# A change to a kernel

A Trainium2 kernel in Tile for eight cores. Each change is traced through the code before it is run; then its result is given, and at the end why.

## The reference

~~~python
import numpy as np
import jax
import jax.numpy as jnp
def _softmax(x, axis=-1):
    return jax.nn.softmax(x, axis=axis)
def _gelu(x):
    return jax.nn.gelu(x, approximate=True)
def _silu(x):
    return jax.nn.silu(x)
def _sigmoid(x):
    return jax.nn.sigmoid(x)
def _layernorm(x, axis=-1, eps=1e-5):
    m = jnp.mean(x, axis=axis, keepdims=True)
    v = jnp.var(x, axis=axis, keepdims=True)
    return (x - m) / jnp.sqrt(v + eps)
def _scatter_add(tgt, idx, src, axis=0):
    return tgt.at[idx].add(src)
def _segment_sum(src, seg, n):
    return jax.ops.segment_sum(src, seg, n)
kernel_name = 'mk_conv_seq_d2_conv_nchw512_da11cf'
def setup_float32(seed: int = 0):
    np.random.seed(seed)
    _w = jnp.asarray
    def _rec_inputs():
        import jax
        import jax.numpy as jnp
        _gk = jax.random.key(0)
        x = -0.0002928 + 1 * jax.random.normal(jax.random.fold_in(_gk, 1), (8, 512, 32, 32), jnp.float32)
        return x
    x = _rec_inputs()
    def _L0_conv_setup():
        import jax, jax.numpy as jnp
        import numpy as np
        import math
        C = 512
        NUM_HEADS = 8
        HEAD_DIM = C // NUM_HEADS
        GROUPS = 8
        EPS = 1e-05
        key = jax.random.key(0)
        ks = jax.random.split(key, 7)
        B, H, W = (8, 32, 32)
        x = jax.random.normal(ks[0], (B, C, H, W), dtype=jnp.float32)
        gn_scale = jax.random.normal(ks[1], (C,), dtype=jnp.float32) * 0.02 + 1.0
        gn_bias = jax.random.normal(ks[2], (C,), dtype=jnp.float32) * 0.02
        qkv_w = jax.random.normal(ks[3], (3 * C, C), dtype=jnp.float32) / math.sqrt(C)
        qkv_b = jax.random.normal(ks[4], (3 * C,), dtype=jnp.float32) * 0.02
        proj_w = jax.random.normal(ks[5], (C, C), dtype=jnp.float32) / math.sqrt(C)
        proj_b = jax.random.normal(ks[6], (C,), dtype=jnp.float32) * 0.02
        return {'x': x, 'gn_scale': gn_scale, 'gn_bias': gn_bias, 'qkv_w': qkv_w, 'qkv_b': qkv_b, 'proj_w': proj_w, 'proj_b': proj_b}
    _L0_conv_all = _L0_conv_setup()
    _L0_conv_in = {k: v for k, v in _L0_conv_all.items() if k in ('gn_scale', 'gn_bias', 'qkv_w', 'qkv_b', 'proj_w', 'proj_b', )}
    del _L0_conv_all
    def _L1_conv_setup():
        import jax, jax.numpy as jnp
        import numpy as np
        NUM_HEADS = 8
        NUM_GROUPS = 32
        EPS = 1e-05
        key = jax.random.key(0)
        ks = jax.random.split(key, 7)
        B, C, H, W = (8, 512, 32, 32)
        x = jax.random.normal(ks[0], (B, C, H, W), dtype=jnp.float32)
        gn_w = jnp.ones((C,), dtype=jnp.float32)
        gn_b = jnp.zeros((C,), dtype=jnp.float32)
        qkv_w = jax.random.normal(ks[1], (3 * C, C), dtype=jnp.float32) * (1.0 / np.sqrt(C))
        qkv_b = jnp.zeros((3 * C,), dtype=jnp.float32)
        proj_w = jax.random.normal(ks[2], (C, C), dtype=jnp.float32) * (1.0 / np.sqrt(C))
        proj_b = jnp.zeros((C,), dtype=jnp.float32)
        return {'x': x, 'gn_w': gn_w, 'gn_b': gn_b, 'qkv_w': qkv_w, 'qkv_b': qkv_b, 'proj_w': proj_w, 'proj_b': proj_b}
    _L1_conv_all = _L1_conv_setup()
    _L1_conv_in = {k: v for k, v in _L1_conv_all.items() if k in ('gn_w', 'gn_b', 'qkv_w', 'qkv_b', 'proj_w', 'proj_b', )}
    del _L1_conv_all
    return {
        "x": x,
        "L0_conv_gn_scale": _L0_conv_in["gn_scale"],
        "L0_conv_gn_bias": _L0_conv_in["gn_bias"],
        "L0_conv_qkv_w": _L0_conv_in["qkv_w"],
        "L0_conv_qkv_b": _L0_conv_in["qkv_b"],
        "L0_conv_proj_w": _L0_conv_in["proj_w"],
        "L0_conv_proj_b": _L0_conv_in["proj_b"],
        "L1_conv_gn_w": _L1_conv_in["gn_w"],
        "L1_conv_gn_b": _L1_conv_in["gn_b"],
        "L1_conv_qkv_w": _L1_conv_in["qkv_w"],
        "L1_conv_qkv_b": _L1_conv_in["qkv_b"],
        "L1_conv_proj_w": _L1_conv_in["proj_w"],
        "L1_conv_proj_b": _L1_conv_in["proj_b"],
    }
def reference_float32(x, L0_conv_gn_scale, L0_conv_gn_bias, L0_conv_qkv_w, L0_conv_qkv_b, L0_conv_proj_w, L0_conv_proj_b, L1_conv_gn_w, L1_conv_gn_b, L1_conv_qkv_w, L1_conv_qkv_b, L1_conv_proj_w, L1_conv_proj_b):
    import jax
    import jax.numpy as jnp
    def _L0_conv_ref(x, gn_scale, gn_bias, qkv_w, qkv_b, proj_w, proj_b):
        import jax, jax.numpy as jnp
        import numpy as np
        import math
        C = 512
        NUM_HEADS = 8
        HEAD_DIM = C // NUM_HEADS
        GROUPS = 8
        EPS = 1e-05
        B, C_, H, W = x.shape
        N = H * W
        residual = x
        xg = x.reshape(B, GROUPS, C_ // GROUPS * H * W)
        mean = xg.mean(axis=-1, keepdims=True)
        var = xg.var(axis=-1, keepdims=True)
        xn = ((xg - mean) * jax.lax.rsqrt(var + EPS)).reshape(B, C_, H, W)
        xn = xn * gn_scale[None, :, None, None] + gn_bias[None, :, None, None]
        xt = xn.reshape(B, C_, N)
        qkv = jnp.einsum('oc,bcn->bon', qkv_w, xt) + qkv_b[None, :, None]
        q, k, v = jnp.split(qkv, 3, axis=1)
        q = q.reshape(B, NUM_HEADS, HEAD_DIM, N)
        k = k.reshape(B, NUM_HEADS, HEAD_DIM, N)
        v = v.reshape(B, NUM_HEADS, HEAD_DIM, N)
        scale = 1.0 / math.sqrt(HEAD_DIM)
        attn = jnp.einsum('bhdi,bhdj->bhij', q, k) * scale
        attn = jax.nn.softmax(attn, axis=-1)
        out = jnp.einsum('bhij,bhdj->bhdi', attn, v)
        out = out.reshape(B, C_, N)
        out = jnp.einsum('oc,bcn->bon', proj_w, out) + proj_b[None, :, None]
        return out.reshape(B, C_, H, W) + residual
    def _L1_conv_ref(x, gn_w, gn_b, qkv_w, qkv_b, proj_w, proj_b):
        import jax, jax.numpy as jnp
        import numpy as np
        NUM_HEADS = 8
        NUM_GROUPS = 32
        EPS = 1e-05
        B, C, H, W = x.shape
        G = NUM_GROUPS
        hd = C // NUM_HEADS
        scale = hd ** (-0.5)
        xg = x.reshape(B, G, C // G, H, W)
        mean = xg.mean(axis=(2, 3, 4), keepdims=True)
        var = xg.var(axis=(2, 3, 4), keepdims=True)
        xn = ((xg - mean) * jax.lax.rsqrt(var + EPS)).reshape(B, C, H, W)
        xn = xn * gn_w[None, :, None, None] + gn_b[None, :, None, None]
        qkv = jnp.einsum('bchw,oc->bohw', xn, qkv_w) + qkv_b[None, :, None, None]
        qkv = qkv.reshape(B, 3, NUM_HEADS, hd, H * W).transpose(1, 0, 2, 4, 3)
        q, k, v = (qkv[0], qkv[1], qkv[2])
        attn = jax.nn.softmax(jnp.einsum('bhqd,bhkd->bhqk', q, k) * scale, axis=-1)
        out = jnp.einsum('bhqk,bhkd->bhqd', attn, v)
        out = out.transpose(0, 1, 3, 2).reshape(B, C, H, W)
        out = jnp.einsum('bchw,oc->bohw', out, proj_w) + proj_b[None, :, None, None]
        return out + x
    def _gn(v, G=32, eps=1e-5):
        B_, C_, H_, W_ = v.shape
        g = v.reshape(B_, G, C_ // G, H_, W_)
        m = jnp.mean(g, axis=(2, 3, 4), keepdims=True)
        s = jnp.var(g, axis=(2, 3, 4), keepdims=True)
        return ((g - m) / jnp.sqrt(s + eps)).reshape(v.shape)
    def _ln_c(v, eps=1e-6):
        m = jnp.mean(v, axis=1, keepdims=True)
        s = jnp.var(v, axis=1, keepdims=True)
        return (v - m) / jnp.sqrt(s + eps)
    def _ln_t(v, eps=1e-5):
        m = jnp.mean(v, axis=-1, keepdims=True)
        s = jnp.var(v, axis=-1, keepdims=True)
        return (v - m) / jnp.sqrt(s + eps)
    def _to_tokens(v):
        B_, C_, H_, W_ = v.shape
        return v.reshape(B_, C_, H_ * W_).transpose(0, 2, 1)
    def _from_tokens(t, like):
        B_, C_, H_, W_ = like.shape
        return t.transpose(0, 2, 1).reshape(B_, C_, H_, W_)
    x = _L0_conv_ref(x, L0_conv_gn_scale, L0_conv_gn_bias, L0_conv_qkv_w, L0_conv_qkv_b, L0_conv_proj_w, L0_conv_proj_b)
    x = _L1_conv_ref(x, L1_conv_gn_w, L1_conv_gn_b, L1_conv_qkv_w, L1_conv_qkv_b, L1_conv_proj_w, L1_conv_proj_b)
    return x
def setup_inputs():
    return {k: jnp.asarray(v).astype(jnp.bfloat16) for k, v in setup_float32(0).items()}
def reference(**inputs):
    out = reference_float32(**{k: v.astype(jnp.float32) for k, v in inputs.items()})
    return jax.tree.map(lambda v: v.astype(jnp.bfloat16), out)
~~~

## The kernel

This version passes the check below.

~~~python
from concourse import bass, mybir
from concourse.libnrt import get_dma_mask_from_physical, logical_to_physical_core_id
from concourse.masks import make_identity
F32 = mybir.dt.float32
BF = mybir.dt.bfloat16
ACT = mybir.ActivationFunctionType
ALU = mybir.AluOpType
ET = mybir.EngineType
GROUPS8 = [list(range(8))]
def input_shard_spec():
    return {"x": (("core_a", "core_b", "hbm"), None, None, None)}
def kernel(tc, ins, outs):
    nc = tc.nc
    out = outs[0]
    lay = [
        dict(g=ins["L0_conv_gn_scale"], b=ins["L0_conv_gn_bias"], qw=ins["L0_conv_qkv_w"], qb=ins["L0_conv_qkv_b"],
             pw=ins["L0_conv_proj_w"], pb=ins["L0_conv_proj_b"], gs=64),
        dict(g=ins["L1_conv_gn_w"], b=ins["L1_conv_gn_b"], qw=ins["L1_conv_qkv_w"], qb=ins["L1_conv_qkv_b"],
             pw=ins["L1_conv_proj_w"], pb=ins["L1_conv_proj_b"], gs=16),
    ]
    x_in = ins["x"].rearrange("b (t p) h w -> (b t) p (h w)", p=128)
    ov = out.rearrange("b (t p) h w -> p b t (h w)", p=128)
    with (
        tc.sbuf_pool(name="const", bufs=1) as cp,
        tc.sbuf_pool(name="work", bufs=2) as wp,
        tc.psum_pool(name="ps", bufs=2) as ps,
        tc.psum_pool(name="pav", bufs=1) as pav,
        tc.psum_pool(name="pmm", bufs=3) as pmm,
        tc.manual_schedule(engines={ET.PE, ET.Activation, ET.Pool, ET.SP}),
    ):
        xs = [cp.tile([128, 1024], BF, name=f"x{t}") for t in range(4)]
        vrow = [cp.tile([24, 128], BF, name=f"vrow{l}") for l in range(2)]
        def vload(l):
            for k, off, n in (("g", 0, 4), ("b", 4, 4), ("qb", 12, 12), ("pb", 8, 4)):
                nc.gpsimd.dma_start(out=vrow[l][off:off + n, :], in_=lay[l][k].rearrange("(n p) -> n p", p=128))
        wq = [cp.tile([128, 4, 1536], BF, name=f"wq{l}") for l in range(2)]
        wpj = [cp.tile([128, 4, 512], BF, name=f"wp{l}") for l in range(2)]
        def wload(l, r0, n):
            nc.sync.dma_start_transpose(out=wq[l][:, :, r0:r0 + n], in_=lay[l]["qw"][r0:r0 + n, :])
        for t in range(4):
            (nc.sync if t % 2 == 0 else nc.scalar).dma_start(out=xs[t][:], in_=x_in[t])
        vload(0)
        wload(0, 512, 128)
        wload(0, 0, 128)
        wload(0, 1024, 256)
        wload(0, 640, 384)
        wload(0, 128, 384)
        wload(0, 1280, 256)
        nc.sync.dma_start_transpose(out=wpj[0][:], in_=lay[0]["pw"][:, :])
        wload(1, 512, 512)
        wload(1, 0, 512)
        wload(1, 1024, 512)
        nc.sync.dma_start_transpose(out=wpj[1][:], in_=lay[1]["pw"][:, :])
        wz = cp.tile([128, 256], BF, name="wz")
        nc.vector.memset(wz[:], 0.0)
        mh = cp.tile([128, 4], F32, name="mh")
        nc.vector.memset(mh[:], -0.5)
        c8 = cp.tile([128, 4, 2], F32, name="c8")
        nc.vector.memset(c8[:], 0.0)
        nc.vector.memset(c8[:, :, 1:2], 1e-5)
        ident = cp.tile([128, 128], BF, name="ident")
        make_identity(nc, ident[:])
        gm = []
        for l in range(2):
            gs = lay[l]["gs"]
            m = cp.tile([128, 128], F32, name=f"gm{l}")
            nc.gpsimd.memset(m[:], 1.0 / gs)
            mv = m[:].rearrange("p (g s) -> p g s", s=gs)
            nc.gpsimd.affine_select(out=mv, in_=mv, pattern=[[-gs, 128 // gs], [0, gs]], compare_op=ALU.is_ge, fill=0.0,
                                    base=0, channel_multiplier=1)
            nc.gpsimd.affine_select(out=mv, in_=mv, pattern=[[gs, 128 // gs], [0, gs]], compare_op=ALU.is_ge, fill=0.0,
                                    base=gs - 1, channel_multiplier=-1)
            gm.append(m)
        gms = cp.tile([128, 128], F32, name="gms")
        nc.vector.tensor_scalar(out=gms[:], in0=gm[1][:], scalar1=1.0 / 1024, scalar2=None, op0=ALU.mult)
        vtl = [cp.tile([128, 8, 65], BF, name=f"v{j}") for j in range(8)]
        for j in range(8):
            nc.gpsimd.memset(vtl[j][:, :, 64:65], 1.0)
        vload(1)
        vec = [cp.tile([128, 24], F32, name=f"vec{l}") for l in range(2)]
        vecb = [cp.tile([128, 24], BF, name=f"vecb{l}") for l in range(2)]
        def vec_setup(l):
            tpv = pmm.tile([128, 24], BF, tag="mm", name=f"tpv{l}")
            nc.tensor.transpose(out=tpv[:], in_=vrow[l][:], identity=ident[0:24, 0:24])
            nc.vector.tensor_copy(vec[l][:], tpv[:])
            nc.vector.tensor_copy(vecb[l][:], vec[l][:])
        def warm(k, pool=pmm, tag="mm"):
            w = pool.tile([128, 256], F32, tag=tag, name="warm")
            for _ in range(k):
                nc.tensor.matmul(w[:], lhsT=wz[:, 0:128], rhs=wz[:], start=True, stop=True)
        xn = [cp.tile([128, 1024], BF, name=f"xn{t}") for t in range(4)]
        qt = [cp.tile([128, 1024], BF, name=f"q{p}") for p in range(4)]
        kt = [cp.tile([128, 1024], BF, name=f"k{p}") for p in range(4)]
        at = [cp.tile([128, 1024], BF, name=f"at{p}") for p in range(4)]
        y0 = [cp.tile([128, 1024], BF, name=f"y{t}") for t in range(4)]
        pieces = [(0, 512, (0, 1)), (0, 512, (2, 3)), (512, 256, (0, 1, 2, 3)), (768, 256, (0, 1)), (768, 256, (2, 3))]
        yo = [cp.tile([128, len(o), n], BF, name=f"yo{k}") for k, (i, n, o) in enumerate(pieces)]
        rv = [cp.tile([128, 8, len(o), n], BF, name=f"rv{k}") for k, (i, n, o) in enumerate(pieces)]
        piece_of = {(i + d, o): (k, os.index(o), d) for k, (i, n, os) in enumerate(pieces) for o in os for d in range(0, n, 256)}
        rcs = cp.tile([128, 2, 64], F32, name="rcs")
        flg = cp.tile([2, 8], F32, name="flg")
        flr = cp.tile([2, 8, 8], F32, name="flr")
        ones = cp.tile([128, 2], F32, name="ones")
        nc.vector.memset(ones[:], 1.0)
        sA = [cp.tile([128, 4, 2], F32, name=f"sA{l}") for l in range(2)]
        st1 = cp.tile([128, 4, 2, 6], F32, name="st1")
        sL = cp.tile([128, 4, 2], F32, name="sL")
        def stats_dve(src, n, dst, f=1.0):
            st = wp.tile([128, max(n // 512, 1), 6], F32, tag="st", bufs=4)
            for h in range(max(n // 512, 1)):
                nc.vector.bn_stats(out=st[:, h, :], in_=src[:, h * 512:min(n, (h + 1) * 512)])
            nc.vector.bn_aggr(out=dst, in_=st[:])
            nc.vector.scalar_tensor_tensor(out=dst[:, 1:2], in0=dst[:, 0:1], scalar=dst[:, 0:1], in1=dst[:, 1:2],
                                           op0=ALU.mult, op1=ALU.add)
        def gn_finish(l, pg, src):
            gam, bet = vec[l][:, 0:4], vec[l][:, 4:8]
            g8 = wp.tile([128, 4, 2], F32, tag="g8")
            nc.vector.tensor_tensor(out=g8[:], in0=pg, in1=c8[:], op=ALU.add)
            ve = wp.tile([128, 4], F32, tag="ve")
            nc.vector.tensor_tensor(out=ve[:], in0=g8[:, :, 0], in1=g8[:, :, 0], op=ALU.mult)
            nc.vector.tensor_tensor(out=ve[:], in0=g8[:, :, 1], in1=ve[:], op=ALU.subtract)
            rs = wp.tile([128, 4], F32, tag="rs")
            nc.gpsimd.tensor_tensor(out=rs[:], in0=ve[:], in1=mh[:], op=ALU.pow)
            a4 = wp.tile([128, 4], F32, tag="a4")
            b4 = wp.tile([128, 4], F32, tag="b4")
            nc.vector.tensor_tensor(out=a4[:], in0=rs[:], in1=gam, op=ALU.mult)
            nc.vector.tensor_tensor(out=b4[:], in0=g8[:, :, 0], in1=a4[:], op=ALU.mult)
            nc.vector.tensor_tensor(out=b4[:], in0=bet, in1=b4[:], op=ALU.subtract)
            for t in range(4):
                nc.vector.tensor_scalar(out=xn[t][:, 0:512], in0=src[t][:, 0:512], scalar1=a4[:, t:t + 1],
                                        scalar2=b4[:, t:t + 1], op0=ALU.mult, op1=ALU.add)
            for t in range(2, 4):
                nc.vector.tensor_scalar(out=xn[t][:, 512:1024], in0=src[t][:, 512:1024], scalar1=a4[:, t:t + 1],
                                        scalar2=b4[:, t:t + 1], op0=ALU.mult, op1=ALU.add)
            for t in range(2):
                nc.scalar.activation(out=xn[t][:, 512:1024], in_=src[t][:, 512:1024], func=ACT.Identity,
                                     scale=a4[:, t:t + 1], bias=b4[:, t:t + 1])
        pbxs = [cp.tile([128, 4], F32, name=f"pbx{l}") for l in range(2)]
        def pbias(l, pool=pmm, tag="mm"):
            pb = pool.tile([128, 4], F32, tag=tag, name="pb")
            for o in range(4):
                for c in range(4):
                    nc.tensor.matmul(pb[:, o:o + 1], lhsT=wpj[l][:, c, o * 128:(o + 1) * 128],
                                     rhs=vecb[l][:, 20 + c:21 + c], start=(c == 0), stop=(c == 3))
            nc.vector.tensor_add(pbxs[l][:], pb[:], vec[l][:, 8:12])
        def qk_group(l, which, p, h, on_act=False):
            o0 = (0 if which == "q" else 512) + p * 128
            dstt = qt[p] if which == "q" else kt[p]
            mm = pmm.tile([128, 512], F32, tag="mm", name="mm")
            for c in range(4):
                nc.tensor.matmul(mm[:], lhsT=wq[l][:, c, o0:o0 + 128], rhs=xn[c][:, h * 512:(h + 1) * 512],
                                 start=(c == 0), stop=(c == 3))
                if c < 3:
                    yield 2
            bcol = 12 + o0 // 128
            if on_act:
                nc.scalar.activation(out=dstt[:, h * 512:(h + 1) * 512], in_=mm[:], func=ACT.Identity,
                                     bias=vec[l][:, bcol:bcol + 1])
            else:
                nc.vector.tensor_scalar(out=dstt[:, h * 512:(h + 1) * 512], in0=mm[:],
                                        scalar1=vec[l][:, bcol:bcol + 1], scalar2=None, op0=ALU.add)
            yield 2
        def v_group(l, half, jj):
            mm = pmm.tile([128, 2, 256], F32, tag="mm", name="mm")
            for a in range(2):
                j = jj * 2 + a
                for c in range(4):
                    nc.tensor.matmul(mm[:, a, :], lhsT=xn[c][:, j * 128:(j + 1) * 128],
                                     rhs=wq[l][:, c, 1024 + half * 256:1024 + (half + 1) * 256],
                                     start=(c == 0), stop=(c == 3))
                    if (a, c) != (1, 3):
                        yield 1
            for a in range(2):
                j = jj * 2 + a
                nc.vector.tensor_copy(vtl[j][:, half * 4:(half + 1) * 4, 0:64],
                                      mm[:, a, :].rearrange("p (h d) -> p h d", d=64))
            yield 1
        def proj_mm(l, mm, o, i, n, pairs, shared=False):
            for p in pairs:
                nc.tensor.matmul(mm, lhsT=wpj[l][:, p, o * 128:(o + 1) * 128], rhs=at[p][:, i:i + n],
                                 start=(p == 0 and not (shared and o % 2)), stop=(p == 3), skip_group_check=shared)
        def proj_evac(l, src, dst, mm, o, i, n, accum=None):
            nc.vector.scalar_tensor_tensor(out=dst(o, i, n), in0=mm, scalar=pbxs[l][:, o:o + 1],
                                           in1=src[o][:, i:i + n], op0=ALU.add, op1=ALU.add, accum_out=accum)
        def proj(l, src, dst, after_proj, o, i, n):
            mm = pmm.tile([128, 512], F32, tag="mm", name="mm")
            for p in range(4):
                proj_mm(l, mm[:, :n], o, i, n, [p])
                if p < 3:
                    yield n // 256
            proj_evac(l, src, dst, mm[:, :n], o, i, n)
            after_proj(o, i, n)
            yield n // 256
        def layer(l, src, dst, after_proj):
            pbx = pbxs[l]
            units = [(p, 256 * q) for p in range(4) for q in range(2)] + [(p, 512) for p in range(4)]
            units += [(p, 768) for p in range(4)]
            fill = [(0, max(4 * p + h - 2, 0), qk_group(l, "k", p, h)) for p in range(1, 4) for h in range(2)]
            fill += [(0, 4 * p - 2, qk_group(l, "q", p, 0)) for p in range(1, 4)]
            fill += [(0, 14 + 2 * p, qk_group(l, "q", p, 1)) for p in range(4)]
            fill += [(0, 8 * v + 1 + j // 2, v_group(l, v, j)) for v in range(2) for j in range(4)]
            fill += [(19, 22 + o, proj(l, src, dst, after_proj, o, 0, 512)) for o in range(4)]
            fill += [(27, 29, proj(l, src, dst, after_proj, o, 512, 256)) for o in range(4)]
            fill.sort(key=lambda f: f[1])
            done = [0]
            def filler(n):
                marks = ((-1, 0), (11, 136), (18, 168), (26, 203), (29, 216), (31, 216))
                for (n0, g0), (n1, g1) in zip(marks, marks[1:]):
                    if n0 < n <= n1:
                        goal = g0 + (g1 - g0) * (n - n0) / (n1 - n0)
                while fill:
                    first, last, work = fill[0]
                    if n < first or (done[0] >= goal and n < last):
                        break
                    try:
                        done[0] += next(work)
                    except StopIteration:
                        fill.pop(0)
            for g in (qk_group(l, "k", 0, 0), qk_group(l, "q", 0, 0, on_act=True), qk_group(l, "k", 0, 1)):
                for _ in g:
                    pass
            if l == 0:
                pbias_now = {15: lambda: pbias(0), 3: lambda: vec_setup(1)}
            else:
                pbias_now = {}
            state = {}
            def s_step(u, b):
                p, i = units[u]
                for a in range(2):
                    j = b * 4 + a * 2
                    s = ps.tile([128, 2, 2, 256], F32, tag="s", name="s")
                    for jj in range(2):
                        for e in range(2):
                            nc.tensor.matmul(s[:, e, jj, :],
                                             lhsT=kt[p][e * 64:(e + 1) * 64, (j + jj) * 128:(j + jj + 1) * 128],
                                             rhs=qt[p][e * 64:(e + 1) * 64, i:i + 256], start=True, stop=True)
                    pt = wp.tile([128, 2, 2, 256], BF, tag="p", bufs=8, name="p")
                    nc.scalar.activation(out=pt[:], in_=s[:], func=ACT.Exp, scale=0.125)
                    state[u, b, a] = pt
            def av_step(u, b, halves=(0, 1)):
                p, i = units[u]
                if b == 0 and 0 in halves:
                    state[u, "av"] = pav.tile([128, 2, 2, 65], F32, tag="av", name=f"av{l}_{u}")
                av = state[u, "av"]
                for a in halves:
                    pt = state.pop((u, b, a))
                    for jj in range(2):
                        j = b * 4 + a * 2 + jj
                        for e in range(2):
                            for it in range(2):
                                nc.tensor.matmul(av[:, e, it, :], lhsT=pt[:, e, jj, it * 128:(it + 1) * 128],
                                                 rhs=vtl[j][:, p * 2 + e, :], start=(j == 0 and it == 0 and e == 0),
                                                 stop=(j == 7), skip_group_check=True)
                if b == 1 and 1 in halves:
                    an = wp.tile([128, 2, 128], BF, tag="an", name="an")
                    rc = rcs[:, l, u * 4:u * 4 + 4].rearrange("p (e t o) -> p e t o", e=2, t=2)
                    nc.vector.reciprocal(out=rc, in_=av[:, :, :, 64:65])
                    nc.vector.tensor_tensor(out=an[:].rearrange("p t (e d) -> p e t d", e=2), in0=av[:, :, :, 0:64],
                                            in1=rc.to_broadcast([128, 2, 2, 64]), op=ALU.mult)
                    state[u, "an"] = an
            def tr(u):
                p, i = units[u]
                an = state.pop((u, "an"))
                tp = pmm.tile([128, 256], BF, tag="mm", name="tp")
                for it in range(2):
                    nc.tensor.transpose(out=tp[:, it * 128:(it + 1) * 128], in_=an[:, it, :], identity=ident[:])
                nc.vector.tensor_copy(at[p][:, i:i + 256], tp[:])
            steps = [(u, b) for u in range(len(units)) for b in range(2)]
            LAG = 2
            N = len(steps)
            pend_tr = []
            for n in range(N):
                s_step(*steps[n])
                if n >= LAG:
                    av_step(*steps[n - LAG])
                    if pend_tr and pend_tr[0][0] <= n:
                        tr(pend_tr.pop(0)[1])
                    u, b = steps[n - LAG]
                    if b == 2 - 1:
                        pend_tr.append((n + 1, u))
                if n in pbias_now:
                    pbias_now[n]()
                filler(n)
            assert not fill
            (_, u10), u11 = pend_tr.pop(0), units.index(units[-1])
            assert not pend_tr
            av_step(*steps[N - 2])
            tr(u10)
            av_step(*steps[N - 1], halves=(0,))
            pm = ps.tile([128, 4, 256], F32, tag="s", name="pm")
            pl = [pm[:, o, :] for o in range(4)]
            for o in range(4):
                proj_mm(l, pl[o], o, 768, 256, [0], True)
            av_step(*steps[N - 1], halves=(1,))
            for o in range(4):
                proj_mm(l, pl[o], o, 768, 256, [1], True)
                nc.tensor.matmul(pl[o], lhsT=ident[:], rhs=src[o][:, 768:1024], start=False, stop=False,
                                 skip_group_check=True)
            tr(u11)
            for o in range(4):
                proj_mm(l, pl[o], o, 768, 256, [2], True)
            for o in range(4):
                proj_mm(l, pl[o], o, 768, 256, [3], True)
            for o in range(4):
                acc = sL[:, o, 0:1] if l == 0 else None
                if o % 2 == 0:
                    nc.vector.tensor_scalar(out=dst(o, 768, 256), in0=pl[o], scalar1=pbx[:, o:o + 1],
                                            scalar2=0.0 if l == 0 else None, op0=ALU.add,
                                            op1=ALU.add if l == 0 else ALU.bypass, accum_out=acc)
                else:
                    nc.scalar.activation(out=dst(o, 768, 256), in_=pl[o], func=ACT.Identity, bias=pbx[:, o:o + 1],
                                         accum_out=acc)
                after_proj(o, 768, 256)
        warm(32)
        vec_setup(0)
        def act_stats(src, dst):
            junk = wp.tile([128, 1024], BF, tag="junk", bufs=4)
            n = src.shape[1]
            nc.scalar.activation(out=junk[:, :n], in_=src, func=ACT.Identity, scale=1.0 / 1024, accum_out=dst[:, 0:1])
            junk = wp.tile([128, 1024], BF, tag="junk", bufs=4)
            nc.scalar.activation(out=junk[:, :n], in_=src, func=ACT.Square, scale=1.0 / 32, accum_out=dst[:, 1:2])
        s3 = cp.tile([128, 2], F32, name="s3")
        stats_dve(xs[0], 1024, sA[0][:, 0, :])
        stats_dve(xs[2], 1024, sA[0][:, 2, :])
        stats_dve(xs[3], 512, sA[0][:, 3, :])
        act_stats(xs[1][:], sA[0][:, 1, :])
        act_stats(xs[3][:, 512:1024], s3[:])
        nc.vector.scalar_tensor_tensor(out=sA[0][:, 3, :], in0=sA[0][:, 3, :], scalar=0.5, in1=s3[:], op0=ALU.mult,
                                       op1=ALU.add)
        pg = pmm.tile([128, 4, 2], F32, tag="mm", name="pg0")
        nc.tensor.matmul(pg[:], lhsT=gm[0][:], rhs=sA[0][:], start=True, stop=True)
        warm(16)
        gn_finish(0, pg[:], xs)
        def after0(o, i, n):
            if i < 768:
                nc.vector.bn_stats(out=st1[:, o, i // 512, :], in_=y0[o][:, i:i + n])
                if i == 512:
                    d = sA[1][:, o, :]
                    nc.vector.bn_aggr(out=d, in_=st1[:, o])
                    nc.vector.scalar_tensor_tensor(out=d[:, 1:2], in0=d[:, 0:1], scalar=d[:, 0:1], in1=d[:, 1:2],
                                                   op0=ALU.mult, op1=ALU.add)
                    nc.vector.tensor_scalar(out=d, in0=d, scalar1=0.75, scalar2=None, op0=ALU.mult)
            else:
                junk = wp.tile([128, 1024], BF, tag="junk", bufs=4)
                if o % 2 == 0:
                    nc.vector.scalar_tensor_tensor(out=junk[:, 0:256], in0=y0[o][:, 768:1024], scalar=1.0,
                                                   in1=y0[o][:, 768:1024], op0=ALU.mult, op1=ALU.mult,
                                                   accum_out=sL[:, o, 1:2])
                else:
                    nc.scalar.activation(out=junk[:, 0:256], in_=y0[o][:, 768:1024], func=ACT.Square,
                                         accum_out=sL[:, o, 1:2])
        layer(0, xs, lambda o, i, n: y0[o][:, i:i + n], after0)
        p1 = ps.tile([128, 4, 2], F32, tag="s", name="pg1")
        nc.tensor.matmul(p1[:], lhsT=gm[1][:], rhs=sA[1][:], start=True, stop=False, skip_group_check=True)
        pbias(1)
        warm(8)
        nc.tensor.matmul(p1[:], lhsT=gms[:], rhs=sL[:], start=False, stop=True, skip_group_check=True)
        warm(18)
        gn_finish(1, p1[:], y0)
        with tc.collective(replica_groups=GROUPS8, shared_outs=[*(r[:] for r in rv), flr[:]],
                           sems=len(pieces) + 1) as cc:
            def send(k):
                i, n, os = pieces[k]
                for arm in tc.SwitchCoreId([ET.Pool, ET.SP], n=128):
                    rank = arm.logical % 8
                    base = arm.logical - rank
                    dst = logical_to_physical_core_id(base)
                    if rank:
                        cc.remote_dma(rv[k][:, rank].rearrange("p a b -> p (a b)"),
                                      yo[k][:].rearrange("p a b -> p (a b)"), remote_sem=cc.sems[k], pid=dst % 8,
                                      routing_id=arm.pa.rid,
                                      dma_engine_mask=get_dma_mask_from_physical(arm.pa.phys % 128, dst))
                    else:
                        if k == 0:
                            cc.wait_entry_barrier(synchronizes=[rv[k][:]])
                        total = sum(bin(get_dma_mask_from_physical(logical_to_physical_core_id(base + r), dst)).count("1")
                                    for r in range(1, 8))
                        cc.wait_inc(cc.sems[k], total, acquire=[rv[k][:]])
                        for a, o in enumerate(os):
                            nc.sync.dma_start(out=ov[:, 1:8, o, i:i + n], in_=rv[k][:, 1:8, a, :])
                            nc.sync.dma_start(out=ov[:, 0, o, i:i + n], in_=yo[k][:, a, :])
            def after1(o, i, n):
                k, a, d = piece_of[i, o]
                if o == pieces[k][2][-1] and d + n == pieces[k][1]:
                    send(k)
            def dst1(o, i, n):
                k, a, d = piece_of[i, o]
                return yo[k][:, a, d:d + n]
            layer(1, y0, dst1, after1)
            mx = wp.tile([128, 2], F32, tag="mx")
            nc.vector.tensor_reduce(out=mx[:, 0:1], in_=rcs[:], axis=mybir.AxisListType.XY, op=ALU.max)
            nc.vector.tensor_reduce(out=mx[:, 1:2], in_=rcs[:], axis=mybir.AxisListType.XY, op=ALU.min)
            nc.vector.tensor_scalar(out=mx[:, 0:1], in0=mx[:, 0:1], scalar1=1e25, scalar2=None, op0=ALU.is_le)
            nc.vector.scalar_tensor_tensor(out=mx[:, 0:1], in0=mx[:, 1:2], scalar=1e-30, in1=mx[:, 0:1], op0=ALU.is_ge,
                                           op1=ALU.mult)
            pf = pmm.tile([2, 1], F32, tag="mm", name="pf")
            nc.tensor.matmul(pf[:], lhsT=ones[:], rhs=mx[:, 0:1], start=True, stop=True)
            nc.vector.tensor_copy(flg[:], pf[:].to_broadcast([2, 8]))
            inc = cc.remote_dma_broadcast_einops(flr[:], flg[:], remote_sem=cc.sems[-1], repeat="R p f -> S p R f")
            cc.wait_inc(cc.sems[-1], inc, acquire=[flr[:]])
        low = wp.tile([2, 1], F32, tag="low")
        nc.vector.tensor_reduce(out=low[:], in_=flr[:], axis=mybir.AxisListType.XY, op=ALU.min)
        bad = cp.tile([2, 1], mybir.dt.int32, name="bad")
        nc.vector.tensor_scalar(out=bad[:], in0=low[:], scalar1=127.5, scalar2=None, op0=ALU.is_lt)
        unsafe = nc.values_load(bad[0:1, 0:1], min_val=0, max_val=1)
        def slow_layer(l, src, dst):
            for t in range(4):
                stats_dve(src[t], 1024, sA[l][:, t, :])
            pg = pmm.tile([128, 4, 2], F32, tag="mm", name="pgs")
            nc.tensor.matmul(pg[:], lhsT=gm[l][:], rhs=sA[l][:], start=True, stop=True)
            gn_finish(l, pg[:], src)
            todo = [qk_group(l, w, p, h) for w in ("q", "k") for p in range(4) for h in range(2)]
            todo += [v_group(l, v, j) for v in range(2) for j in range(4)]
            for g in todo:
                for _ in g:
                    pass
            for p in range(4):
                for i in range(0, 1024, 128):
                    an = wp.tile([128, 2, 128], BF, tag="an", name="an")
                    for e in range(2):
                        r = slice(e * 64, (e + 1) * 64)
                        s = ps.tile([128, 2, 512], F32, tag="s", name="s")
                        for h in range(2):
                            nc.tensor.matmul(s[:, h, :], lhsT=qt[p][r, i:i + 128], rhs=kt[p][r, h * 512:(h + 1) * 512],
                                             start=True, stop=True)
                        m = wp.tile([128, 2], F32, tag="m")
                        nc.vector.tensor_reduce(out=m[:, 0:1], in_=s[:], axis=mybir.AxisListType.XY, op=ALU.max)
                        nc.vector.tensor_scalar(out=m[:, 0:1], in0=m[:, 0:1], scalar1=-0.125, scalar2=None, op0=ALU.mult)
                        pt = wp.tile([128, 8, 128], BF, tag="p", bufs=8, name="p")
                        nc.scalar.activation(out=pt[:].rearrange("p a b -> p (a b)"), in_=s[:].rearrange("p a b -> p (a b)"),
                                             func=ACT.Exp, scale=0.125, bias=m[:, 0:1], accum_out=m[:, 1:2])
                        tp = pmm.tile([128, 8, 128], BF, tag="mm", name="tps")
                        for j in range(8):
                            nc.tensor.transpose(out=tp[:, j, :], in_=pt[:, j, :], identity=ident[:])
                        pj = wp.tile([128, 8, 128], BF, tag="p", bufs=8, name="p")
                        nc.vector.tensor_copy(pj[:], tp[:])
                        av = pav.tile([128, 64], F32, tag="av", name="avs")
                        for j in range(8):
                            nc.tensor.matmul(av[:], lhsT=pj[:, j, :], rhs=vtl[j][:, p * 2 + e, 0:64], start=(j == 0),
                                             stop=(j == 7))
                        nc.vector.reciprocal(out=m[:, 1:2], in_=m[:, 1:2])
                        nc.vector.tensor_scalar(out=an[:, 0, r], in0=av[:], scalar1=m[:, 1:2], scalar2=None, op0=ALU.mult)
                    tq = pmm.tile([128, 128], BF, tag="mm", name="tq")
                    nc.tensor.transpose(out=tq[:], in_=an[:, 0, :], identity=ident[:])
                    nc.vector.tensor_copy(at[p][:, i:i + 128], tq[:])
            for o in range(4):
                for i in range(0, 1024, 256):
                    for _ in proj(l, src, dst, lambda *a: None, o, i, 256):
                        pass
        with tc.If(unsafe):
            slow_layer(0, xs, lambda o, i, n: y0[o][:, i:i + n])
            slow_layer(1, y0, dst1)
            with tc.collective(replica_groups=GROUPS8, shared_outs=[r[:] for r in rv], sems=len(pieces)) as c2:
                for k, (i, n, os) in enumerate(pieces):
                    inc = c2.remote_dma_broadcast_einops(rv[k][:].rearrange("p r a b -> p r (a b)"),
                                                         yo[k][:].rearrange("p a b -> p (a b)"), remote_sem=c2.sems[k],
                                                         repeat="R p f -> S p R f")
                    c2.wait_inc(c2.sems[k], inc, acquire=[rv[k][:]])
                    for a, o in enumerate(os):
                        nc.sync.dma_start(out=ov[:, :, o, i:i + n], in_=rv[k][:, :, a, :])
~~~

## The check

Each version is built for the chip and then run in the instruction-level simulator with its race detector on. The run must end, and the outputs must be finite and agree with the reference within bounds. A version can fail by a data race, a semaphore race, a deadlock, NaN or inf, wrong values, a read of memory that it has not written, or a refusal by the build. The simulator fills memory that was never written with NaN and refuses most reads of bytes that still belong to an earlier tile. Tile gives a tile its slot at its first write; tiles of one tag take their slots in the order in which the code first writes them, while other ready work may be reordered; a deadlock over slots is found when the kernel is built.

## Change 1, to the kernel above

~~~diff
--- before.py
+++ after.py
@@ -102,6 +102,8 @@
         flr = cp.tile([2, 8, 8], F32, name="flr")
         ones = cp.tile([128, 2], F32, name="ones")
         nc.vector.memset(ones[:], 1.0)
+        shift = cp.tile([128, 1], F32, name="shift")
+        nc.vector.memset(shift[:], -60.0)
         sA = [cp.tile([128, 4, 2], F32, name=f"sA{l}") for l in range(2)]
         st1 = cp.tile([128, 4, 2, 6], F32, name="st1")
         sL = cp.tile([128, 4, 2], F32, name="sL")
@@ -235,7 +237,7 @@
                                              lhsT=kt[p][e * 64:(e + 1) * 64, (j + jj) * 128:(j + jj + 1) * 128],
                                              rhs=qt[p][e * 64:(e + 1) * 64, i:i + 256], start=True, stop=True)
                     pt = wp.tile([128, 2, 2, 256], BF, tag="p", bufs=8, name="p")
-                    nc.scalar.activation(out=pt[:], in_=s[:], func=ACT.Exp, scale=0.125)
+                    nc.scalar.activation(out=pt[:], in_=s[:], func=ACT.Exp, scale=0.125, bias=shift[:])
                     state[u, b, a] = pt
             def av_step(u, b, halves=(0, 1)):
                 p, i = units[u]
@@ -390,7 +392,7 @@
             mx = wp.tile([128, 2], F32, tag="mx")
             nc.vector.tensor_reduce(out=mx[:, 0:1], in_=rcs[:], axis=mybir.AxisListType.XY, op=ALU.max)
             nc.vector.tensor_reduce(out=mx[:, 1:2], in_=rcs[:], axis=mybir.AxisListType.XY, op=ALU.min)
-            nc.vector.tensor_scalar(out=mx[:, 0:1], in0=mx[:, 0:1], scalar1=1e25, scalar2=None, op0=ALU.is_le)
+            nc.vector.tensor_scalar(out=mx[:, 0:1], in0=mx[:, 0:1], scalar1=1e30, scalar2=None, op0=ALU.is_le)
             nc.vector.scalar_tensor_tensor(out=mx[:, 0:1], in0=mx[:, 1:2], scalar=1e-30, in1=mx[:, 0:1], op0=ALU.is_ge,
                                            op1=ALU.mult)
             pf = pmm.tile([2, 1], F32, tag="mm", name="pf")
~~~

### Trace

1. The diff, in order.
 - Hunk 1: a new `[128, 1]` F32 tile `shift` in pool `const` (bufs=1), filled with -60.0 by a VectorE memset during setup.
 - Hunk 2: the `Exp` activation in `s_step` takes `bias=shift[:]`. It reads the PSUM tile of tag `s` and writes the bf16 tile of tag `p`.
 - Hunk 3: the upper bound of the safety test on `rcs` goes from 1e25 to 1e30.

2. Is `shift` written before it is read, and kept? `nc.vector.memset(shift[:], -60.0)` covers all 128 rows and the single column. It stands beside `nc.vector.memset(ones[:], 1.0)`, long before `layer(0, ...)` is called. The name `shift` appears nowhere else, so with its own name in a bufs=1 pool it shares a slot with no other tile. Nothing later writes it. Tile records the write-to-read dependency from VectorE to ScalarE and emits the wait; later reads are reads only.

3. Is the operand legal? ScalarE takes bias as a `[128,1]` per-partition SBUF operand. The Trainium skill's page on ScalarE states `out = func(scale * in + bias)`, with one fused affine before the lookup. `in_=s[:]` has 128 partitions, matching `shift`. `qk_group` with `on_act=True` already combines a PSUM input with a `vec[l][:, bcol:bcol + 1]` bias, also F32 SBUF. The legality question ends there.

4. Space: SBUF per partition is roughly xs 8 KiB, wq 24, wpj 8, vtl 8.1, the five sets xn/qt/kt/at/y0 40, yo 8, rv 64, `p` 16, `junk` 8, and a few KiB of small tiles. That is about 190 KiB against about 208 usable. A 4-byte column, even padded, is harmless. No PSUM tile is added.

5. Does softmax survive the shift? Every exponential in a row is multiplied by e^-60 = 8.8e-27. `av_step` puts both the numerator and the ones-column sum (column 64 of `vtl`) through the same `pt`, and `an` is their quotient, so the factor cancels.

6. Does any intermediate underflow? Normalised channels against weights of variance 1/512 give q and k of about unit variance; the 64-term dot has deviation about 8, and after 0.125 about 1. Scores mostly lie within about -7 to 7. The exponentials run from e^-67 = 8e-30 to e^-53 = 1e-23. The bf16 smallest normal is about 1.2e-38, so all are normal and keep their usual relative precision. Products with v of order 0.001 to 4 stay above 1e-33 in practice, and the sum dominates anyway in fp32 PSUM.

7. Reciprocal: a typical row sum is 1024 × 1.65 × 8.8e-27 = 1.5e-23, so `rc` is about 7e22. `av` values around 1e-24 times 7e22 give order 0.1, finite. First unit u=0, middle u=8 and last u=15 all use the same formula and write `rcs[:, l, u*4:u*4+4]`, that is columns 0..3, 32..35 and 60..63; the 16 units fill all 64 columns of each layer. Layer 1 normalises again, so its scores have the same scale.

8. Could the guard now choose the slow branch wrongly? The maximum of `rcs` near 1e23 passes `is_le` 1e30, giving 1. The minimum, near 1e21 or more, passes `is_ge` 1e-30, giving 1. `pf` sums 128 ones to 128, and `is_lt` 127.5 gives `bad` 0. So `unsafe` is 0 on every core. Even the old 1e25 bound would hold here.

9. Is 1e30 too lax? It admits row sums down to 1e-30, where exponentials are still well above 1.2e-38 for the dominant terms. The given inputs come nowhere near it. The constant is representable in an fp32 immediate.

10. Order and slots: no tile of tags `s`, `p`, `av` or `mm` is added, moved or removed, and no semaphore of `cc` changes. The bias pointer lengthens each activation by about 93 ns by the skill's timing, which shifts overlap only; the waits on `s` and `p` remain dependency-driven. The memset sits between independent memsets on VectorE and waits on nothing, so it adds no cycle. `slow_layer` does not use `shift`; it carries its own `bias=m[:, 0:1]`.

11. Weighing: no fault was found. The riskiest new access is the ScalarE read of `shift` in every `s_step`, closed by the full-tile memset in setup. The riskiest number is the e^-60 scale, closed by the bf16 range and the shared ones-column denominator. The forecast is that the version should pass.

Verdict before the run: it passes the check (chance of passing: 95 in 100).

### Result

The version passed the check.

## Why change 1 passed

A near version produced NaN or inf:

~~~text
concourse.bass_interp.WorkerFailure: Worker process crashed during simulation: 1 (exit code 1), 2 (exit code 1), 3 (exit code 1), 4 (exit code 1), 5 (exit code 1), 6 (exit code 1), 7 (exit code 1), 8 (exit code 1)
Worker 1 raised bass_rust.NonfiniteError: dt.float32@s_345_set:[[1024, 128], [1, 1024]]_acted has 55899 nonfinite elements, 42.647552490234375%
(The other workers' errors are in this exception's `raised`, and on stderr.)
~~~

From that version to this one:

~~~diff
--- before.py
+++ after.py
@@ -103,4 +103,6 @@
         ones = cp.tile([128, 2], F32, name="ones")
         nc.vector.memset(ones[:], 1.0)
+        shift = cp.tile([128, 1], F32, name="shift")
+        nc.vector.memset(shift[:], -60.0)
         sA = [cp.tile([128, 4, 2], F32, name=f"sA{l}") for l in range(2)]
         st1 = cp.tile([128, 4, 2, 6], F32, name="st1")
@@ -236,5 +238,5 @@
                                              rhs=qt[p][e * 64:(e + 1) * 64, i:i + 256], start=True, stop=True)
                     pt = wp.tile([128, 2, 2, 256], BF, tag="p", bufs=8, name="p")
-                    nc.scalar.activation(out=pt[:], in_=s[:], func=ACT.Exp, scale=60.0)
+                    nc.scalar.activation(out=pt[:], in_=s[:], func=ACT.Exp, scale=0.125, bias=shift[:])
                     state[u, b, a] = pt
             def av_step(u, b, halves=(0, 1)):
@@ -391,5 +393,5 @@
             nc.vector.tensor_reduce(out=mx[:, 0:1], in_=rcs[:], axis=mybir.AxisListType.XY, op=ALU.max)
             nc.vector.tensor_reduce(out=mx[:, 1:2], in_=rcs[:], axis=mybir.AxisListType.XY, op=ALU.min)
-            nc.vector.tensor_scalar(out=mx[:, 0:1], in0=mx[:, 0:1], scalar1=1e25, scalar2=None, op0=ALU.is_le)
+            nc.vector.tensor_scalar(out=mx[:, 0:1], in0=mx[:, 0:1], scalar1=1e30, scalar2=None, op0=ALU.is_le)
             nc.vector.scalar_tensor_tensor(out=mx[:, 0:1], in0=mx[:, 1:2], scalar=1e-30, in1=mx[:, 0:1], op0=ALU.is_ge,
                                            op1=ALU.mult)
~~~

The riskiest place is the rewritten activation, `func=ACT.Exp, scale=0.125, bias=shift[:]`. A fp32 exponential overflows once its argument exceeds about 88.7. The 64-term dot product of unit-variance q and k has deviation about 8. So `scale=0.125` gives scores of deviation about 1, and -60 moves them to roughly -67 to -53. The results, 8e-30 to 1e-23, are normal numbers in bf16.

The added factor e^-60 enters the numerator and the ones column of `vtl` alike, so `rc` removes it. `rcs` stays near 7e22 and passes both bounds of the guard, so `unsafe` is 0.

The near version had `scale=60.0` and no bias on this line. There a dot product above 88.7/60 = 1.48 overflows, which is 0.185 deviations and about 42.7 percent of a normal distribution. The message reports 42.647552490234375% nonfinite in a `dt.float32` result named after `s_345`, which fits the exponential of tag `s`. The scale alone prevents this: a bias of -60 beside `scale=60.0` would still overflow above a dot product of about 2.5 (not run).

The rule combines the code's affine and the skill page's `out = func(scale * in + bias)` with the fp32 range.

On a chip. No chip run of this version is shown, and a pass in the simulator leaves that open.

The trace in hindsight. The forecast was right. Step 6 decided it, by bounding the exponent, with steps 5, 7 and 8 closing cancellation, reciprocal and guard. The near version's overflow share agrees with step 6's dot deviation of about 8.

Step 10 is false in one detail: "The memset sits between independent memsets on VectorE". A memset of `ones` precedes it, but in code order the next VectorE instruction is `nc.vector.tensor_copy(vec[l][:], tpv[:])` in `vec_setup(0)`, which waits on a transpose. The memset itself still waits on nothing.

The other numbers recount, including the 16 units filling 64 columns. The result shows only that the outputs agree within the bounds for these inputs; that no exponential underflowed and that `unsafe` was 0 rest on the estimates of steps 6 to 8. No step rested on left-out lines.

To carry over. When the scale or bias of a softmax exponential changes, bound scale times score plus bias against the fp32 overflow point near 88.7 and the output's smallest normal. Then check that the factor cancels in the denominator and that any guard on the reciprocal still holds.
